# A change to a kernel

A Trainium2 kernel in raw Bass. Each change is traced through the code before it is run; then its result is given, and at the end why.

## The inputs

From the reference program:

~~~python
kernel_name = 'mk_hybrid_d2_jaxref_r8_10b596'
~~~

The reference program's inputs, by name, type and shape:

~~~text
L0_attn_a_x: float32 [1, 2048, 128]
L0_attn_a_W_in: float32 [3072, 128]
L0_attn_a_b_in: float32 [3072]
L0_attn_a_W_out: float32 [128, 1024]
L0_attn_a_b_out: float32 [128]
L0_attn_b_qkv_w: float32 [384, 128]
L0_attn_b_qkv_b: float32 [384]
L0_attn_b_kn_g: float32 [8]
L0_attn_b_kn_b: float32 [8]
L0_attn_b_vn_g: float32 [8]
L0_attn_b_vn_b: float32 [8]
L0_attn_b_temperature: float32 [16, 1, 1]
L0_attn_b_attn_bias: float32 [16, 8, 8]
L0_attn_b_p1_w: float32 [128, 128]
L0_attn_b_p1_b: float32 [128]
L0_attn_b_p2_w: float32 [128, 128]
L0_attn_b_p2_b: float32 [128]
L0_ffn_gate_w1: float32 [128, 128]
L0_ffn_gate_b1: float32 [128]
L0_ffn_gate_w2: float32 [8, 128]
L0_ffn_gate_b2: float32 [8]
L0_ffn_W1: float32 [512, 128]
L0_ffn_b1: float32 [512]
L0_ffn_W2: float32 [128, 512]
L0_ffn_b2: float32 [128]
L0_ffn_TW1: float32 [8, 512, 128]
L0_ffn_Tb1: float32 [8, 512]
L0_ffn_TW2: float32 [8, 128, 512]
L0_ffn_Tb2: float32 [8, 128]
L1_attn_a_Wq: float32 [128, 128]
L1_attn_a_bq: float32 [128]
L1_attn_a_Wk: float32 [128, 128]
L1_attn_a_bk: float32 [128]
L1_attn_a_Wv: float32 [128, 128]
L1_attn_a_bv: float32 [128]
L1_attn_a_Wo: float32 [128, 128]
L1_attn_a_bo: float32 [128]
L1_attn_b_ln_g: float32 [128]
L1_attn_b_ln_b: float32 [128]
L1_attn_b_qkv_w: float32 [384, 128]
L1_attn_b_qkv_b: float32 [384]
L1_attn_b_gate_w: float32 [128, 128]
L1_attn_b_gate_b: float32 [128]
L1_attn_b_proj_w: float32 [128, 128]
L1_attn_b_proj_b: float32 [128]
L1_ffn_W_r: float32 [128, 128]
L1_ffn_W_k: float32 [128, 128]
L1_ffn_W_v: float32 [128, 128]
L1_ffn_mu_r: float32 [128]
L1_ffn_mu_k: float32 [128]
~~~

## The kernel

This version passes the check below. Parts that the changes do not touch are left out, as marked.

~~~python
from contextlib import ExitStack
import numpy as np
import concourse.bass as bass
from concourse import mybir
ALU = mybir.AluOpType
ACT = mybir.ActivationFunctionType
AX_X = mybir.AxisListType.X
F32 = mybir.dt.float32
F32R = mybir.dt.float32r
BF16 = mybir.dt.bfloat16
P = 128
T = 2048
CW = 512
NC = T // CW
NT = T // P
EPS = 1e-5
HEADS = 16
# ... lines 18 to 20 left out
    def sb(self, name, shape, dt=F32):
        return self.stack.enter_context(self.nc.sbuf_tensor(f"{self.prefix}_{name}", shape, dt))
    def ps(self, name, shape, dt=F32):
        return self.stack.enter_context(self.nc.psum_tensor(f"{self.prefix}_{name}", shape, dt))
    def sem(self, name):
        return self.stack.enter_context(self.nc.semaphore(f"{self.prefix}_{name}"))
def chunk(c):
    return slice(c * CW, (c + 1) * CW)
def tile(t):
    return slice(t * P, (t + 1) * P)
class Norm:
    def __init__(self, scope):
        self.mean, self.centred, self.squared, self.var, self.std, self.diag, self.spread, self.out, self.recip = (
            scope.sem(n) for n in ("mean", "centred", "squared", "var", "std", "diag", "spread", "out", "recip"))
        self.runs = 0
def layernorm(nc, norm, const, x, out):
    b = NC * norm.runs
    norm.runs += 1
    with ExitStack() as stack:
        s = Scope(nc, stack, f"ln{norm.runs}")
        cen = s.sb("centred", [P, T])
        sq = s.sb("squared", [P, T])
        std = s.sb("std", [P, NC, 4])
        rstd = s.sb("rstd", [P, NC, 4])
        diag = s.sb("diag", [P, NC, 4, P])
        spread = s.ps("spread", [P, NC, CW])
        var = s.ps("var", [P, NC, CW])
        with nc.Block(no_gpsimd_drain=True) as block:
            @block.tensor
            def _(pe):
                def variances(c):
                    pe.wait_ge(norm.squared, b + c + 1)
                    for j in range(4):
                        last = nc.tensor.matmul(var[:, c, j:j + 1], sq[:, tile(4 * c + j)], const["mean"][:, 0:1],
                                                start=True, stop=True)
                    last.then_inc(norm.var, 1)
                def spread_out(c):
                    pe.wait_ge(norm.diag, b + c + 1)
                    nc.tensor.matmul(spread[:, c], const["ones"][:], diag[:, c].rearrange("p j q -> p (j q)"),
                                     start=True, stop=True).then_inc(norm.spread, 1)
                for c in range(NC):
                    nc.tensor.matmul(spread[:, c], const["mean"][:], x[:, chunk(c)],
                                     start=True, stop=True).then_inc(norm.mean, 1)
                variances(0)
                for c in range(1, NC):
                    variances(c)
                    spread_out(c - 1)
                spread_out(NC - 1)
            @block.scalar
            def _(act):
                def square(c):
                    act.wait_ge(norm.centred, b + c + 1)
                    nc.scalar.activation(sq[:, chunk(c)], cen[:, chunk(c)], ACT.Square).then_inc(norm.squared, 1)
                def root(c):
                    act.wait_ge(norm.var, b + c + 1)
                    nc.scalar.activation(std[:, c], var[:, c, 0:4], ACT.Sqrt, bias=const["eps"][:]).then_inc(norm.std, 1)
                square(0)
                for c in range(1, NC):
                    square(c)
                    root(c - 1)
                root(NC - 1)
            @block.vector
            def _(dve):
                def diagonal(c):
                    dve.wait_ge(norm.std, b + c + 1)
                    nc.vector.reciprocal(rstd[:, c], std[:, c]).then_inc(norm.recip, 1)
                    dve.wait_ge(norm.recip, b + c + 1)
                    nc.vector.tensor_tensor(diag[:, c], const["ident"][:, None, :].broadcast_to([P, 4, P]),
                                            rstd[:, c, :, None].broadcast_to([P, 4, P]),
                                            ALU.mult).then_inc(norm.diag, 1)
                def scale(c):
                    dve.wait_ge(norm.spread, b + c + 1)
                    dve.wait_ge(norm.centred, b + c + 1)
                    nc.vector.tensor_tensor(out[:, chunk(c)], spread[:, c], cen[:, chunk(c)],
                                            ALU.mult).then_inc(norm.out, 1)
                for c in range(NC):
                    dve.wait_ge(norm.mean, b + c + 1)
                    nc.vector.tensor_tensor(cen[:, chunk(c)], x[:, chunk(c)], spread[:, c],
                                            ALU.subtract).then_inc(norm.centred, 1)
                diagonal(0)
                for c in range(1, NC):
                    diagonal(c)
                    scale(c - 1)
# ... lines 104 to 110 stand in the diff
PAIR_COLS = 6 * P
def pair_schedule(following):
    ahead = {}
    def place(c, kts, items):
        for k, item in enumerate(items):
            ahead.setdefault((c, kts[k * len(kts) // len(items)]), []).append(item)
    place(0, range(0, 4), prepare(2))
    place(1, range(0, 4), maxima(2))
    place(1, [4], [TURN[2]])
    place(1, range(4, 8), prepare(3))
    place(2, range(0, 8), maxima(3))
    place(2, [8], [TURN[3]])
    if following:
        place(3, range(4, 8), prepare(0))
        place(3, range(8, 10), maxima(0))
        place(3, range(9, 11), prepare(1))
        place(3, [11], [TURN[0]])
        place(3, range(12, 16), maxima(1)[:8])
    plan = []
    for c in range(NC):
        keys = 4 * c + 4
        for kt in range(keys):
            plan.append(("score", "act", c, kt))
            if kt >= LAG:
                plan.append(("value", None, c, kt - LAG))
            elif c:
                plan.append(("value", None, c - 1, 4 * c + kt - LAG))
            if c and kt == DEN_STEP:
                plan.append(("den", "act", c - 1))
            if c and kt == OUT_STEP:
                plan.append(("out", "dve", c - 1))
            plan += ahead.get((c, kt), [])
    last = [TURN[1]] if following else []
    for item in [("value", None, NC - 1, NT - 2), ("value", None, NC - 1, NT - 1), ("den", "act", NC - 1),
                 ("out", "dve", NC - 1)]:
        plan += last[:2]
        last = last[2:]
        plan.append(item)
    return plan
def prepare(c):
# ... lines 151 to 157 stand in the diff
def added_to(c, kt):
    return (c, kt + 2) if c and kt < 2 else (c, kt)
def last_maximum(c):
    return maxima(c)[-1]
INCREMENTS = {
    "filled": lambda p: 1 if p[1] else 0,
    "dve_read": lambda p: 1 if p[1] == "dve" else 0,
    "act_read": lambda p: 1 if p[1] == "act" else 0,
# ... lines 166 to 172 stand in the diff
    "dve_added": lambda p: 1 if p[0] == "value" and p[3] % 2 == 1 and added_to(*p[2:]) == p[2:] else 0,
    "cleared": lambda p: 1 if p[0] == "value" and p[2:] == (0, 1) else 0,
    "rden_done": lambda p: 1 if p[0] == "den" else 0,
    "y_done": lambda p: 1 if p[0] == "den" else 0,
}
class Section:
    def __init__(self, plan, start, turn=None, i=0):
        self.plan, self.start, self.turn, self.i = plan, start, turn, i
        self.fills = [p for p in plan if p[1]]
        self.scores = [p for p in plan if p[0] == "score"]
    def within(self, i):
        return Section(self.plan, self.start, self.turn, i)
    def before(self, sem):
        return self.start[sem] + (self.i * self.turn[sem] if self.turn else 0)
    def after(self, sem, step, pos=None):
        at = self.plan.index(step) if step in self.plan else None
        if at is None or (pos is not None and at >= pos):
            return self.before(sem)
        return self.before(sem) + sum(INCREMENTS[sem](p) for p in self.plan[:at + 1])
def attention_a(nc, const, x, n, w_pairs, bias_pairs, value_bias, out_bias, trig):
    first_plan = prepare(0) + prepare(1) + maxima(0) + [TURN[0]] + maxima(1) + [TURN[1]]
    loop_plan = pair_schedule(True)
    last_plan = pair_schedule(False)
    per_turn = {sem: sum(inc(p) for p in loop_plan) for sem, inc in INCREMENTS.items()}
    at_loop = {sem: sum(inc(p) for p in first_plan) for sem, inc in INCREMENTS.items()}
    lead = Section(first_plan, {sem: 0 for sem in INCREMENTS})
    body = Section(loop_plan, at_loop, per_turn)
    tail = Section(last_plan, {sem: at_loop[sem] + (PAIRS - 1) * per_turn[sem] for sem in INCREMENTS})
    def run(eng, section_of):
        section_of(lead)
        with eng.Fori(0, PAIRS - 1) as i:
            section_of(body.within(i))
        section_of(tail)
    def first(c, kt):
        return max(0, kt - 4 * c) * P
    with ExitStack() as stack:
        s = Scope(nc, stack, "aa")
        w = s.sb("weights", [P, 5 * P])
        wo = s.sb("out_weights", [P, P])
        bias = s.sb("bias", [P, 4])
        vbias = s.sb("value_bias", [P, P])
        cos, sin = trig[:, 0], trig[:, 1]
        obias = s.sb("out_bias", [P, 1])
        t1 = s.sb("turned", [P, 2, CW])
        t2 = s.sb("straight", [P, 2, CW])
        y = s.sb("rotated", [P, 2, CW])
        q_hi = [s.sb(f"q_hi{h}", [P, T], F32R) for h in range(2)]
        q_lo = [s.sb(f"q_lo{h}", [KD + 1, T], F32R) for h in range(2)]
# ... lines 221 to 227 stand in the diff
        acc_p = s.sb("den_even", [P, 2, 2, CW])
        acc_d = s.sb("den_odd", [P, 2, 2, CW])
        zero = s.sb("zero", [P, 2])
        log_den = s.sb("log_den", [P, CW])
        rden = s.sb("rden", [P, CW])
        yv = s.sb("attended", [P, 2, CW])
        slot = s.ps("slot", [P, SLOTS, 2, CW])
        acc_y = s.ps("acc_y", [P, 2, CW])
        loaded = s.sem("weights_loaded")
        out_loaded = s.sem("out_weights_and_bias_loaded")
        filled = s.sem("slots_filled")
        dve_read = s.sem("slots_read_dve")
        act_read = s.sem("slots_read_act")
        turned = s.sem("rope_turned")
        rotated = s.sem("rope_rotated")
        hi_done = s.sem("hi_written")
        lo_done = s.sem("lo_written")
        max_done = s.sem("max_done")
        row_loaded = s.sem("max_rows_loaded")
        value_done = s.sem("value_products")
        pool_added = s.sem("added_even")
        dve_added = s.sem("added_odd")
        rden_done = s.sem("rden_done")
        y_done = s.sem("attended_done")
        prepared = s.sem("ones_and_zeros_prepared")
        cleared = s.sem("den_odd_cleared")
        x_biased = s.sem("x_biased")
        hi_rows = {0: slice(0, KD), 1: slice(KD, P)}
        def slot_of(sec, p):
            return slot[:, sec.fills.index(p) % SLOTS]
        def probs_of(sec, c, kt):
            return probs[:, sec.scores.index(("score", "act", c, kt)) % PROBS]
        with nc.Block(no_gpsimd_drain=True) as block:
            @block.sync
            def _(sp):
                def load(i):
                    sp.dma_start(w[:], w_pairs[:, bass.ts(i, PAIR_COLS)][:, 0:5 * P]).then_inc(loaded, 16)
                    sp.dma_start(bias[:], bias_pairs[:, bass.ts(i, 4)]).then_inc(loaded, 16)
                    sp.dma_start(vbias[:], value_bias[:, bass.ts(i, P)]).then_inc(loaded, 16)
                def load_out(i):
                    sp.dma_start(wo[:], w_pairs[:, bass.ts(i, PAIR_COLS)][:, 5 * P:]).then_inc(out_loaded, 16)
                load(0)
                sp.dma_start(obias[:], out_bias).then_inc(out_loaded, 16)
                load_out(0)
                def section(sec):
                    for p in sec.plan:
                        if p[0] == "turn":
                            c = p[2]
                            sp.wait_ge(act_read, sec.after("act_read", p))
                            for h in range(2):
                                dst = q_lo[h][KD:KD + 1, chunk(c)].rearrange("o (j q) -> o j q", j=4)
                                sp.dma_start(dst.bitcast(F32), rows[4 * h:4 * h + 4, c % 2, :].bitcast(F32))\
                                    .then_inc(row_loaded, 16)
                        elif p == ("v", "dve", NC - 1) and sec.turn:
                            sp.wait_ge(dve_read, sec.after("dve_read", p))
                            load(sec.i + 1)
                        elif p == ("out", "dve", NC - 1) and sec.turn:
                            sp.wait_ge(filled, sec.after("filled", p))
                            load_out(sec.i + 1)
                run(sp, section)
            @block.tensor
            def _(pe):
                pe.wait_ge(prepared, 3)
                def section(sec):
                    if sec is not lead:
                        pe.wait_ge(dve_read, sec.before("dve_read"))
                        pe.wait_ge(act_read, sec.before("act_read"))
                    for pos, p in enumerate(sec.plan):
                        kind = p[0]
                        if p[1]:
                            no = sec.fills.index(p)
                            if no >= SLOTS:
                                old = sec.fills[no - SLOTS]
                                if old[1] == "dve":
                                    pe.wait_ge(dve_read, sec.after("dve_read", old))
                                else:
                                    pe.wait_ge(act_read, sec.after("act_read", old))
                            sl = slot_of(sec, p)
                        if kind == "rope":
                            _, _, which, c = p
                            if c == 0 and which == 1:
                                pe.wait_ge(loaded, 48 if sec is lead else (sec.i + 2) * 48)
                            for b in range(2):
                                last = nc.tensor.matmul(sl[:, b], w[:, tile(2 * which + b)], n[:, chunk(c)],
                                                        start=True, stop=True)
                        elif kind == "v":
                            c = p[2]
                            for j in range(4):
# ... lines 316 to 334 stand in the diff
                            last = nc.tensor.transpose(sl[0:8, 0, 0:P], mx[:, c].rearrange("p h j -> p (h j)"),
                                                       const["ident"][:])
                        elif kind == "score":
                            _, _, c, kt = p
                            if kt == 0:
                                pe.wait_ge(row_loaded, sec.after("row_loaded", TURN[c], pos))
                                pe.wait_ge(lo_done, sec.after("lo_done", ("lo", None, 0, c), pos))
                            a = first(c, kt)
                            q0 = c * CW + a
                            m = CW - a
                            diagonal = kt >= 4 * c
                            for h in range(2):
                                nc.tensor.matmul(sl[:, h, a:], k_st[h][:, tile(kt)], q_hi[h][:, q0:q0 + m],
                                                 start=True, stop=False)
                                last = nc.tensor.matmul(sl[:, h, a:], k_one[h][:, tile(kt)], q_lo[h][:, q0:q0 + m],
                                                        start=False, stop=not diagonal)
                                if diagonal:
                                    last = nc.tensor.matmul(sl[:, h, a:a + P], const["ident_bf"][:],
                                                            const["mask_k"][:], start=False, stop=True)
                        elif kind == "value":
                            _, _, c, kt = p
                            pe.wait_ge(act_read, sec.after("act_read", ("score", "act", c, kt)))
                            if kt == 0:
                                pe.wait_ge(y_done, sec.after("y_done", ("den", "act", (c - 2) % NC), pos))
                            if kt == 4 * c:
                                pe.wait_ge(dve_read, sec.after("dve_read", ("v", "dve", c), pos))
                            a = first(c, kt)
                            for h in range(2):
                                last = nc.tensor.matmul(acc_y[KD * h:KD * h + KD, c % 2, a:],
                                                        v[:, kt, KD * h:KD * h + KD], probs_of(sec, c, kt)[:, h, a:],
                                                        start=(kt == 0), stop=(kt == 4 * c + 3))
                            last.then_inc(value_done, 1)
                        elif kind == "den":
                            c = p[2]
                            pe.wait_ge(pool_added, sec.after("pool_added", ("value", None, c, 4 * c + 2)))
                            pe.wait_ge(dve_added, sec.after("dve_added", ("value", None, c, 4 * c + 3)))
                            if c == 0:
                                pe.wait_ge(cleared, sec.after("cleared", ("value", None, 0, 1)))
                            for h in range(2):
                                o = sl[KD * h:KD * h + KD, 0]
                                nc.tensor.matmul(o, const["ones"][:, 0:KD], acc_p[:, c % 2, h], start=True, stop=False)
                                last = nc.tensor.matmul(o, const["ones"][:, 0:KD], acc_d[:, c % 2, h],
                                                        start=False, stop=True)
                        elif kind == "out":
                            c = p[2]
                            if c == 0:
                                pe.wait_ge(out_loaded, 16 + ((sec.i if sec.turn else PAIRS - 1) + 1) * 16)
                            pe.wait_ge(y_done, sec.after("y_done", ("den", "act", c)))
                            last = nc.tensor.matmul(sl[:, 0], wo[:], yv[:, c % 2], start=True, stop=True)
                        if p[1]:
                            last.then_inc(filled, 1)
                run(pe, section)
            @block.scalar
            def _(act):
                nc.scalar.preload_act_table_set("natural_log_exp_and_others")
                def section(sec):
                    for pos, p in enumerate(sec.plan):
                        if p[0] == "hi":
                            _, _, which, c = p
                            act.wait_ge(rotated, sec.after("rotated", ("rope", "dve", which, c)))
                            for h in range(2):
                                src = y[KD * h:KD * h + KD, which]
                                if which == 0:
                                    outs = (q_hi[h][0:KD, chunk(c)], q_hi[h][KD:P, chunk(c)])
                                else:
                                    outs = (k_st[h][hi_rows[h], chunk(c)], k_one[h][0:KD, chunk(c)])
                                for o in outs:
                                    nc.scalar.activation(o, src, ACT.Copy).then_inc(hi_done, 1)
                        if p[1] != "act":
                            continue
                        sl = slot_of(sec, p)
                        if p[0] == "turn":
                            c = p[2]
                            act.wait_ge(filled, sec.after("filled", p))
                            if sec is not lead:
                                act.wait_ge(row_loaded, sec.after("row_loaded", TURN[(c - 2) % NC], pos))
                            nc.scalar.activation(rows[:, c % 2], sl[0:8, 0, 0:P], ACT.Copy,
                                                 scale=-1.0).then_inc(act_read, 1)
                        elif p[0] == "den":
                            act.wait_ge(filled, sec.after("filled", p))
                            nc.scalar.activation(log_den[:], sl[:, 0], ACT.Ln).then_inc(act_read, 1)
# ... lines 416 to 418 left out
                        else:
# ... lines 420 to 433 left out
                            nc.scalar.activation(probs_of(sec, c, kt)[:, :, a:], sl[:, :, a:], ACT.Exp,
# ... lines 435 to 437 left out
            def _(pool):
                nc.gpsimd.memset(zero[:], 0.0).then_inc(prepared, 1)
                pool.wait_ge(prepared, 3)
                def section(sec):
                    adds, subtractions = sec.before("pool_added"), sec.before("lo_done")
                    for pos, p in enumerate(sec.plan):
# ... lines 444 to 451 left out
                            dst = acc_p[:, c % 2, :, a:]
                            if kt == 0 or (c and kt == 2):
                                pool.wait_ge(filled, sec.after("filled", ("den", "act", (c - 2) % NC), pos))
                            if kt == 0:
                                nc.gpsimd.tensor_tensor(dst, src, zero[:, :, None].broadcast_to([P, 2, CW]),
                                                        ALU.add).then_inc(pool_added, 1)
                            elif c and kt == 2:
                                nc.gpsimd.tensor_tensor(dst, probs_of(sec, c, 0), src,
                                                        ALU.add).then_inc(pool_added, 1)
                            else:
                                nc.gpsimd.tensor_tensor(dst, dst, src, ALU.add).then_inc(pool_added, 1)
                        elif p[0] == "lo":
                            _, _, which, c = p
                            pool.wait_ge(pool_added, adds)
                            for h in range(2):
                                pool.wait_ge(lo_done, subtractions)
                                subtractions = sec.after("lo_done", p) - 1 + h
                                pool.wait_ge(hi_done, sec.after("hi_done", ("hi", None, which, c)))
                                if which == 0:
                                    r = slice(KD * h, KD * h + KD)
                                    src_hi, o = q_hi[h][r, chunk(c)], q_lo[h][0:KD, chunk(c)]
                                else:
                                    src_hi, o = k_st[h][hi_rows[h], chunk(c)], k_st[h][hi_rows[1 - h], chunk(c)]
                                nc.gpsimd.tensor_tensor(o, y[KD * h:KD * h + KD, which], src_hi.bitcast(F32),
                                                        ALU.subtract).then_inc(lo_done, 1)
                run(pool, section)
            @block.vector
            def _(dve):
                for h in range(2):
                    nc.vector.memset(k_one[h][KD:KD + 1, :].bitcast(F32), 1.0).then_inc(prepared, 1)
                dve.wait_ge(out_loaded, 32)
                def section(sec):
                    def add(p, pos):
                        _, _, c, kt = p
                        dve.wait_ge(act_read, sec.after("act_read", ("score", "act", c, kt)))
                        dve.wait_ge(dve_added, sec.after("dve_added", p) - 1)
                        a = first(c, kt)
                        src = probs_of(sec, c, kt)[:, :, a:]
                        dst = acc_d[:, c % 2, :, a:]
                        if kt == 1:
                            nc.vector.memset(acc_d[:, c % 2, :, 0:a], 0.0).then_inc(cleared, 1)
                            nc.vector.tensor_copy(dst, src).then_inc(dve_added, 1)
                        elif kt == 3 and c:
                            dve.wait_ge(filled, sec.after("filled", ("den", "act", (c - 2) % NC), pos))
                            nc.vector.tensor_tensor(dst, probs_of(sec, c, 1), src, ALU.add).then_inc(dve_added, 1)
                        else:
                            nc.vector.tensor_tensor(dst, dst, src, ALU.add).then_inc(dve_added, 1)
                    for pos, p in enumerate(sec.plan):
                        kind = p[0]
                        if INCREMENTS["dve_added"](p):
                            add(p, pos)
                        if kind == "den":
                            c = p[2]
                            dve.wait_ge(rden_done, sec.after("rden_done", p))
                            dve.wait_ge(value_done, sec.after("value_done", ("value", None, c, 4 * c + 3)))
                            nc.vector.tensor_tensor(yv[:, c % 2], acc_y[:, c % 2], rden[:],
                                                    ALU.mult).then_inc(y_done, 1)
                        if p[1] != "dve":
                            continue
                        sl = slot_of(sec, p)
                        if kind == "rope":
                            _, _, which, c = p
                            if c == 0 and which == 1:
                                dve.wait_ge(loaded, 48 if sec is lead else (sec.i + 2) * 48)
                            dve.wait_ge(filled, sec.after("filled", p))
                            nc.vector.scalar_tensor_tensor(t1[:, which], sl[:, 1], bias[:, 2 * which + 1:2 * which + 2],
                                                           cos[:, chunk(c)], ALU.add, ALU.mult).then_inc(turned, 1)
                            nc.vector.scalar_tensor_tensor(t2[:, which], sl[:, 0], bias[:, 2 * which:2 * which + 1],
                                                           sin[:, chunk(c)], ALU.add, ALU.mult).then_inc(dve_read, 1)
                            dve.wait_ge(turned, sec.after("rotated", p))
                            dve.wait_ge(dve_read, sec.after("dve_read", p))
                            if not (sec is lead and c == 0):
                                dve.wait_ge(hi_done, sec.after("hi_done", ("hi", None, which, (c - 1) % NC), pos))
                                dve.wait_ge(lo_done, sec.after("lo_done", ("lo", None, which, (c - 1) % NC), pos))
                            nc.vector.tensor_tensor(y[:, which], t1[:, which], t2[:, which],
                                                    ALU.add).then_inc(rotated, 1)
                        elif kind == "v":
                            c = p[2]
                            dve.wait_ge(filled, sec.after("filled", p))
                            nc.vector.tensor_tensor(v[:, 4 * c:4 * c + 4], sl[:, 0].rearrange("p (t e) -> p t e", e=P),
# ... lines 532 to 548 stand in the diff
                            c = p[2]
                            dve.wait_ge(filled, sec.after("filled", p))
                            nc.vector.tensor_tensor(x[:, chunk(c)], sl[:, 0], x[:, chunk(c)],
                                                    ALU.add).then_inc(dve_read, 1)
                run(dve, section)
                dve.wait_ge(dve_read, tail.after("dve_read", ("out", "dve", NC - 1)))
                nc.vector.tensor_scalar(x[:], x[:], obias[:, 0:1], None, ALU.add).then_inc(x_biased, 1)
HD = P // HEADS
PARTS = 3
TERMS = [(0, 0), (0, 1), (1, 0), (0, 2), (2, 0), (1, 1)]
KROWS = len(TERMS) * HD
PAIRS_H = HEADS // 2
QUADS = HEADS // 4
GROUPS = NT * NC
def head_at(pos):
    return pos // 4 + 4 * (pos % 4)
def project_narrow(nc, n, wq, wk, wv, bq, bk, bv, q_stack, q_cleared, scratch, k_scratch, v_scratch):
    with ExitStack() as stack:
        s = Scope(nc, stack, "ph")
        full = s.sb("full", [P, 2, T])
        rest = s.sb("rest", [P, 2, T])
        parts = s.sb("parts", [P, 2, PARTS, T], BF16)
        v_pad = s.sb("values_padded", [P, NT, HEADS, 32])
        acc = s.ps("acc", [P, 8, CW])
        v_cleared = s.sem("v_cleared")
        v_stored = s.sem("v_stored")
        projected = s.sem("projected")
        full_done = s.sem("full_done")
        hi_done = s.sem("hi_done")
        rest_done = s.sem("rest_done")
        mid_done = s.sem("mid_done")
        lo_done = s.sem("lo_done")
        v_read = s.sem("v_read")
        stored = [s.sem(f"part{j}_stored") for j in range(PARTS)]
        stacked = [s.sem(f"{name}_stacked") for name in ("q", "k")]
        items = [(w, c) for c in range(NC) for w in range(2)]
        def stack_rows(eng, w, j):
            eng.wait_ge(stored[j], 32)
            src = scratch[w, j].rearrange("(pair par d) x -> par d pair x", par=2, d=HD)
            for t, term in enumerate(TERMS):
                if term[w] == j:
                    for par in range(2):
                        r = slice(64 * par + HD * t, 64 * par + HD * t + HD)
                        dst = q_stack[r] if w == 0 else k_scratch[par][HD * t:HD * t + HD]
                        eng.dma_start(dst, src[par]).then_inc(stacked[w], 16)
        with nc.Block(no_gpsimd_drain=True) as block:
            @block.tensor
            def _(pe):
                for i, (w, c) in enumerate(items):
                    nc.tensor.matmul(acc[:, i], (wq, wk)[w], n[:, chunk(c)], start=True,
                                     stop=True).then_inc(projected, 1)
                for g in range(4):
                    pe.wait_ge(full_done, g + 1)
                    for j in range(4):
                        last = nc.tensor.matmul(acc[:, g, tile(j)], n[:, tile(4 * g + j)], wv, start=True, stop=True)
                    last.then_inc(projected, 1)
            @block.vector
            def _(dve):
                for i, (w, c) in enumerate(items):
                    dve.wait_ge(projected, i + 1)
                    nc.vector.tensor_scalar(full[:, w, chunk(c)], acc[:, i], (bq, bk)[w], None,
                                            ALU.add).then_inc(full_done, 1)
                for i, (w, c) in enumerate(items):
                    dve.wait_ge(full_done, i + 1)
                    dve.wait_ge(hi_done, i + 1)
                    nc.vector.tensor_tensor(rest[:, w, chunk(c)], full[:, w, chunk(c)], parts[:, w, 0, chunk(c)],
                                            ALU.subtract).then_inc(rest_done, 1)
                for i, (w, c) in enumerate(items):
                    dve.wait_ge(rest_done, i + 1)
                    dve.wait_ge(mid_done, i + 1)
                    nc.vector.tensor_tensor(parts[:, w, 2, chunk(c)], rest[:, w, chunk(c)], parts[:, w, 1, chunk(c)],
                                            ALU.subtract).then_inc(lo_done, 1)
                dve.wait_ge(v_cleared, 1)
                for g in range(4):
                    dve.wait_ge(projected, 8 + g + 1)
                    for r in range(QUADS):
                        src = acc[:, g].rearrange("p (t j r d) -> p t j r d", t=4, j=4, r=4)[:, :, :, r]
                        shift = bv.rearrange("p (j r d) -> p j r d", j=4, r=4)[:, None, :, r].broadcast_to([P, 4, 4, HD])
                        nc.vector.tensor_tensor(v_pad[:, 4 * g:4 * g + 4, 4 * r:4 * r + 4, HD * r:HD * r + HD], src, shift,
                                                ALU.add).then_inc(v_read, 1)
# ... lines 629 to 654 left out
def softmax_over_heads(nc, const, x, att, q_stack, k_scratch, v_scratch, w_out, b_out):
# ... lines 656 to 658 left out
    SLOTS = 3
# ... lines 660 to 672 left out
    with ExitStack() as stack:
# ... lines 674 to 677 left out
        mx = s.sb("maxima", [P, 2, CW], BF16)
        ex = s.sb("exps", [P, 2, HEADS, CW])
        part = s.sb("part_sums", [P, 8, CW])
# ... lines 681 to 705 left out
        with nc.Block(no_gpsimd_drain=True) as block:
# ... lines 707 to 738 left out
            def _(pe):
                def fill(kind, g, j):
# ... lines 741 to 747 left out
                    sl = slot[:, no % SLOTS]
                    maxima_first = kind == "E" and j % 2 == 0
                    def less_maxima():
                        for e in range(2):
                            last = nc.tensor.matmul(sl[:, e], const["neg_ident_bf"][:], mx[:, g % 2],
                                                    start=maxima_first, stop=not maxima_first)
                        return last
                    def scores():
                        for e in range(2):
                            h = head_at(first_of(j) + 4 * e)
                            rows = slice(64 * e, 64 * e + KROWS)
                            last = nc.tensor.matmul(sl[:, e], k_tile[rows, g % K_BUFS, h],
# ... lines 760 to 786 left out
                def sum_up(g):
# ... lines 788 to 791 left out
                    for i in range(4):
                        last = nc.tensor.matmul(total[:], const["ident"][:], part[:, i], start=(i == 0), stop=(i == 3))
# ... lines 794 to 865 left out
            def _(dve):
                nc.vector.memset(k_tile[:], 0.0).then_inc(cleared, 1)
                def maxima(g):
# ... lines 869 to 872 left out
                    for k, m in enumerate((8, 4, 2, 1)):
                        if k:
                            dve.wait_ge(tree, 4 * g + k)
                        o = r[:, 0:m] if m > 1 else mx[:, g % 2:g % 2 + 1]
                        nc.vector.tensor_tensor(o, r[:, 0:m], r[:, m:2 * m], ALU.max).then_inc(tree, 1)
                def add_heads(g):
# ... lines 879 to 881 left out
                    for half in range(2):
                        dve.wait_ge(read, number["E", g, HALF * half + HALF - 1] + 1)
                        nc.vector.tensor_tensor(part[:, 4 * half:4 * half + 4], ex[:, b, 8 * half:8 * half + 4],
                                                ex[:, b, 8 * half + 4:8 * half + 8], ALU.add).then_inc(added, 1)
                    dve.wait_ge(added, ADDS * g + 2)
                    nc.vector.tensor_tensor(part[:, 0:4], part[:, 0:4], part[:, 4:8], ALU.add).then_inc(added, 1)
# ... lines 888 to 907 left out
def modulated_ffn(nc, const, x, n, w, vec):
    with ExitStack() as stack:
        s = Scope(nc, stack, f"ff{const['ffn_runs']}")
        const["ffn_runs"] += 1
# ... lines 912 to 934 left out
        with nc.Block(no_gpsimd_drain=True) as block:
# ... lines 936 to 982 left out
            def _(dve):
                dve.wait_ge(summed, NC)
                nc.vector.tensor_reduce(rmean[:, 0:1], rsum[:], AX_X, ALU.add).then_inc(averaged, 1)
# ... lines 986 to 988 left out
                nc.vector.tensor_scalar(spread[:], const["ones"][:], rmean[:, 1:2], None, ALU.mult).then_inc(averaged, 1)
# ... lines 990 to 995 left out
                nc.vector.tensor_reduce(mb[:], tmp[:], AX_X, ALU.add).then_inc(mixed_b, 1)
# ... lines 997 to 1015 left out
        self.runs = 0
def mix_ffn(nc, mix, const, x, n, w, mu):
# ... lines 1018 to 1022 left out
        old = s.sb("before", [P, 2, T])
# ... lines 1024 to 1076 left out
def channel_attention(nc, const, x, n, w, vec):
    with ExitStack() as stack:
# ... lines 1079 to 1111 left out
        with nc.Block(no_gpsimd_drain=True) as block:
# ... lines 1113 to 1143 left out
            def _(act):
                for half in range(2):
# ... lines 1146 to 1149 left out
                    nc.scalar.activation(std[:, t], var[:, t], ACT.Sqrt, bias=const["eps"][:],
# ... lines 1151 to 1155 left out
            def _(dve):
# ... lines 1157 to 1169 left out
                for half in range(2):
                    t = slice(HALF * half, HALF * half + HALF)
                    b = STEPS * half
                    nc.vector.tensor_reduce(mean[:, t], kv[:, t], AX_X, ALU.add).then_inc(step, 1)
# ... lines 1174 to 1178 left out
                    nc.vector.tensor_reduce(var[:, t], sq[:, t], AX_X, ALU.add).then_inc(step, 1)
# ... lines 1180 to 1207 left out
def gated_projections(nc, const, n, xn, w, vec, q, k, v_ext):
    with ExitStack() as stack:
# ... lines 1210 to 1235 left out
        with nc.Block(no_gpsimd_drain=True) as block:
            @block.tensor
            def _(pe):
                for c in range(NC):
                    nc.tensor.matmul(ps[:, c], w["gate"], n[:, chunk(c)], start=True, stop=True).then_inc(gate_ps, 1)
                for c in range(NC):
                    pe.wait_ge(gated, c + 1)
                    nc.tensor.matmul(ps[:, c], const["mean"][:], gate[:, chunk(c)], start=True, stop=True).then_inc(mean_ps, 1)
# ... lines 1244 to 1294 left out
def linear_attention(nc, const, x, q, k, v_ext, w, vec):
    with ExitStack() as stack:
# ... lines 1297 to 1336 left out
        with nc.Block(no_gpsimd_drain=True) as block:
# ... lines 1338 to 1355 left out
            def _(pe):
                pe.wait_ge(cleared, 1)
                def emit(step, base):
                    if has(step, base, 1):
# ... lines 1360 to 1369 left out
                        nc.tensor.transpose(kt_ps[:, 0:P], k_tile[:, b], const["ident"][:]).then_inc(turned, 1)
# ... lines 1371 to 1390 left out
                nc.tensor.matmul(st_ps[:, 0:2 * P], const["zero_bf"], const["zero_bf2"], start=True, stop=False,
# ... lines 1392 to 1397 left out
            def _(act):
                def emit(step, base):
                    if has(step, base, 0):
# ... lines 1401 to 1403 left out
                        nc.scalar.activation(nd[:, 1, bass.ts(t, P)], nd_ps[:, b, tile(1)], ACT.Identity,
                                             bias=const["eps"][:]).then_inc(nd_out, 1)
# ... lines 1406 to 1413 left out
            def _(dve):
# ... lines 1415 to 1422 left out
                def emit(step, base):
                    if has(step, base, 2):
                        spread_q(base + step + 2, step % 2)
                    if has(step, base, 1):
# ... lines 1427 to 1430 left out
                        nc.vector.tensor_tensor(prod[:, b], qk[:].rearrange("p g (h q) -> p (g h) q", h=4),
                                                const["causal"][:, None, :].broadcast_to([P, HEADS, P]),
# ... lines 1433 to 1453 left out
        self.tiles = {k: scope.sb(f"w_{k}", list(dram[k].shape), dram[k].dtype) for k in names}
# ... lines 1455 to 1466 left out
CONST_NAMES = ("mean", "ones", "ident", "eps", "causal", "ident_bf", "neg_ident_bf", "mask_q", "mask_k", "zeros_bf")
def build(nc, dram, out):
# ... lines 1469 to 1471 left out
    with ExitStack() as stack:
# ... lines 1473 to 1481 left out
        consts = Loads(nc, s, dram, CONST_NAMES, "const")
# ... lines 1483 to 1571 left out
def shape_constants():
# ... lines 1573 to 1582 left out
    return {
        "mean": np.full((P, P), 1.0 / P, f), "ones": np.ones((P, P), f), "ident": np.eye(P, dtype=f),
        "eps": np.full((P, 1), EPS, f), "causal": np.triu(np.ones((P, P), f)),
        "ident_bf": np.eye(P).astype(b), "neg_ident_bf": (-np.eye(P)).astype(b),
        "mask_q": np.triu(np.full((P, P), masked), 1).astype(b), "mask_k": np.tril(np.full((P, P), masked), -1).astype(b),
# ... lines 1588 to 1592 left out
def lay_out(a):
# ... lines 1594 to 1601 left out
    swap = np.arange(hw).reshape(HEADS, 2, KD // 2)[:, ::-1].reshape(-1)
    pairs, biases = [], []
    for p in range(PAIRS):
        r = slice(P * p, P * p + P)
        qk = [(w[o:o + hw][i], b[o:o + hw][i]) for o in (0, hw) for i in (np.arange(hw)[r], swap[r])]
# ... lines 1607 to 1651 left out
~~~

## The check

Each version is built for the chip and then run in the instruction-level simulator with its race detector on. The run must end, and the outputs must be finite and agree with the reference within bounds. A version can fail by a data race, a semaphore race, a deadlock, NaN or inf, wrong values, a read of memory that it has not written, or a refusal by the build. The simulator fills memory that was never written with NaN and refuses most reads of bytes that still belong to an earlier tile.

## Change 1, to the kernel above

~~~diff
--- before.py
+++ after.py
@@ -104,7 +104,6 @@
                 scale(NC - 1)
 KD = 64
 PAIRS = HEADS * KD // P
-MAX_W = 2 * CW
 SLOTS = 3
 PROBS = 5
 LAG = 2
@@ -151,7 +150,7 @@
     return [("rope", "dve", 1, c), ("rope", "dve", 0, c), ("v", "dve", c), ("hi", None, 1, c), ("hi", None, 0, c),
             ("lo", None, 1, c), ("lo", None, 0, c)]
 def maxima(c):
-    return [("max", "dve", h, qt, g) for qt in range(4 * c, 4 * c + 4) for h in range(2) for g in range(qt // 8 + 1)]
+    return [("max", "dve", qt, g) for qt in range(4 * c, 4 * c + 4) for g in range(c + 1)]
 DEN_STEP = LAG
 OUT_STEP = LAG + 1
 TURN = [("turn", "act", c) for c in range(NC)]
@@ -166,7 +165,7 @@
     "rotated": lambda p: 1 if p[0] == "rope" else 0,
     "hi_done": lambda p: 4 if p[0] == "hi" else 0,
     "lo_done": lambda p: 2 if p[0] == "lo" else 0,
-    "max_done": lambda p: 1 if p[0] == "max" and p == last_maximum(p[3] // 4) else 0,
+    "max_done": lambda p: 1 if p[0] == "max" and p == last_maximum(p[2] // 4) else 0,
     "row_loaded": lambda p: 32 if p[0] == "turn" else 0,
     "value_done": lambda p: 1 if p[0] == "value" else 0,
     "pool_added": lambda p: 1 if p[0] == "value" and p[3] % 2 == 0 and added_to(*p[2:]) == p[2:] else 0,
@@ -221,7 +220,7 @@
         k_st = [s.sb(f"k_stack{h}", [P, T], F32R) for h in range(2)]
         k_one = [s.sb(f"k_one{h}", [KD + 1, T], F32R) for h in range(2)]
         v = s.sb("values", [P, NT, P])
-        part = s.sb("part_max", [P, NC, 2, 4, 2])
+        part = s.sb("part_max", [P, NC, 2, 4, NC])
         mx = s.sb("maxima", [P, NC, 2, 4])
         rows = s.sb("max_rows", [8, 2, P], F32R)
         probs = s.sb("probs", [P, PROBS, 2, CW])
@@ -316,19 +315,21 @@
                                 last = nc.tensor.matmul(sl[:, 0, tile(j)], n[:, tile(4 * c + j)],
                                                         w[:, tile(4)], start=True, stop=True)
                         elif kind == "max":
-                            _, _, h, qt, g = p
+                            _, _, qt, g = p
                             if p == maxima(qt // 4)[0]:
                                 pe.wait_ge(hi_done, sec.after("hi_done", ("hi", None, 0, qt // 4), pos))
-                            keys = min(MAX_W, (qt + 1) * P - g * MAX_W)
-                            for b in range((keys + CW - 1) // CW):
-                                m = min(CW, keys - b * CW)
-                                k0 = g * MAX_W + b * CW
-                                diagonal = k0 + m == (qt + 1) * P
-                                last = nc.tensor.matmul(sl[:, b, 0:m], q_hi[h][hi_rows[h], tile(qt)], k_st[h][hi_rows[h], k0:k0 + m],
-                                                        start=True, stop=not diagonal)
-                                if diagonal:
-                                    last = nc.tensor.matmul(sl[:, b, m - P:m], const["ident_bf"][:],
-                                                            const["mask_q"][:], start=False, stop=True)
+                            k0 = g * CW
+                            m = min(CW, (qt + 1) * P - k0)
+                            diagonal = k0 + m == (qt + 1) * P
+                            for h in range(2):
+                                last = nc.tensor.matmul(sl[:, h, 0:m], q_hi[h][hi_rows[h], tile(qt)],
+                                                        k_st[h][hi_rows[h], k0:k0 + m], start=True, stop=not diagonal)
+                            if diagonal:
+                                for swap in range(2):
+                                    for h in range(2):
+                                        r = hi_rows[h ^ swap]
+                                        last = nc.tensor.matmul(sl[:, h, m - P:m], const["ident_bf"][r],
+                                                                const["mask_q"][r], start=False, stop=swap == 1)
                         elif kind == "turn":
                             c = p[2]
                             pe.wait_ge(max_done, sec.after("max_done", last_maximum(c), pos))
@@ -532,17 +533,17 @@
                                                     vbias[:, None, :].broadcast_to([P, 4, P]),
                                                     ALU.add).then_inc(dve_read, 1)
                         elif kind == "max":
-                            _, _, h, qt, g = p
+                            _, _, qt, g = p
                             c, j = qt // 4, qt % 4
-                            keys = min(MAX_W, (qt + 1) * P - g * MAX_W)
+                            keys = min(CW, (qt + 1) * P - g * CW)
                             dve.wait_ge(filled, sec.after("filled", p))
-                            o = part[:, c, h, j, g:g + 1] if c >= 2 else mx[:, c, h, j:j + 1]
-                            nc.vector.tensor_reduce(o, sl.rearrange("p b m -> p (b m)")[:, 0:keys], AX_X,
-                                                    ALU.max).then_inc(dve_read, 1)
+                            o = part[:, c, :, j, g:g + 1] if c else mx[:, c, :, j:j + 1]
+                            nc.vector.tensor_reduce(o, sl[:, :, 0:keys], AX_X, ALU.max).then_inc(dve_read, 1)
                             if p == last_maximum(c):
                                 dve.wait_ge(dve_read, sec.after("dve_read", p))
-                                if c >= 2:
-                                    nc.vector.tensor_reduce(mx[:, c], part[:, c], AX_X, ALU.max).then_inc(max_done, 1)
+                                if c:
+                                    nc.vector.tensor_reduce(mx[:, c], part[:, c, :, :, 0:c + 1], AX_X,
+                                                            ALU.max).then_inc(max_done, 1)
                                 else:
                                     dve.sem_inc(max_done, 1)
                         elif kind == "out":
~~~

### Trace

Step 1, the hunks in order.
- Hunk 1 drops `MAX_W`.
- Hunk 2 makes a `max` item `(qt, g)` with `g in range(c + 1)`, so one item carries both heads and at most 512 keys.
- Hunk 3 moves the chunk lookup of `max_done` from `p[3]` to `p[2]`.
- Hunk 4 widens `part` to `[P, NC, 2, 4, NC]`.
- Hunk 5 (PE) puts head h in bank h of a slot and splits the diagonal mask into two 64-row matmuls per head.
- Hunk 6 (DVE) reduces both banks at once and sends c = 1 through `part` as well.

Step 2, item counts. Old `maxima` lengths were 8, 8, 16, 16 for c = 0..3; the new ones are 4, 8, 12, 16. `place` spreads any list by `k * len(kts) // len(items)`: twelve items over `range(0, 4)` give three per step, and four over `range(8, 10)` give two per step. Does `maxima(1)[:8]` cut anything off? The new c = 1 list is 4 × 2 = 8 items, so all are placed and `last_maximum(1)`, which is `("max","dve",7,1)`, is in the loop plan. For c = 0 the last is `(3,0)`, for c = 2 `(11,2)`, for c = 3 `(15,3)`. With `p[2] // 4` these map to 0, 1, 2, 3, so `max_done` still counts one per chunk and four per turn. DVE raises it once per chunk, by `sem_inc` for c = 0 and by the final reduce otherwise. The counts agree.

Step 3, slots and deadlock. The number of fills per section changes, and `slot_of` takes the index within the section modulo 3. If a section's total is not a multiple of 3, could the next section's first fill hit an unread slot? PE opens each non-lead section with `pe.wait_ge(dve_read, sec.before("dve_read"))` and the same for `act_read`; all fills of the section before are read by then. Within a section, fill `no` waits for the read of `no - SLOTS`. Both sides derive their numbers from the same plan, and every engine follows plan order, so fewer items in that order create no cycle. `PROBS` depends on scores only: 4 + 8 + 12 + 16 = 40 per turn, a multiple of 5, untouched.

Step 4, operands of the main matmul. For qt = 0, g = 0: k0 = 0, m = 128, diagonal. For qt = 6: g = 0 gives m = min(512, 896) = 512, k0 + m = 512 against 896, so no mask; g = 1 gives m = 896 − 512 = 384, diagonal. For qt = 15: g = 0..2 give 512 undivided, g = 3 gives 512 with k0 + m = 2048, diagonal. Every m is at least 128 and at most 512, so one output stays within one bank. Only g = c is diagonal, and its last 128 columns are `m - P:m`. The keys up to qt are covered once each.
The first item of a chunk, `(4c, 0)`, waits on `hi_done` for `("hi", None, 0, c)`; the `which = 1` item precedes it in `prepare`, so this covers q and k for both heads. `hi_rows[h]` is read, while `lo` writes `k_st[h][hi_rows[1 - h]]`, disjoint rows.

Step 5, the mask values. Does a 64-row product add the right thing? With `r = 0:64`, `ident_bf[r]` is [64, 128] and `mask_q[r]` [64, 128]: output rows 0..63 get their mask rows and rows 64..127 get zero. The other half does the reverse. `masked` multiplies zeros, so it must be finite; the earlier full product multiplied the same entries by the same zeros. For h = 0 the rows are `hi_rows[0]`, then `hi_rows[1]`; for h = 1 `hi_rows[1]`, then `hi_rows[0]`. Each bank receives both halves exactly once, with `start=False`, and `stop` set on the second. Each bank has one `start=True`, and the bits cleared belong to that bank only. Both operands of each product start at the same partition, 0 or 64, which the tile-position rule of the Trainium skill's TensorE page requires.

Step 6, bank access by row tiles. The PSUM page of the Trainium skill warns that TensorE writes from different row tiles into one bank × quadrant at once collide. On a diagonal item the PE order is: main rows 0 → bank 0, main rows 64 → bank 1, mask rows 0 → bank 0, mask rows 64 → bank 1, then mask rows 64 → bank 0, mask rows 0 → bank 1. Can the fifth overlap the third in bank 0? The fifth uses rows 64 and must stream after the fourth, which uses the same rows. The fourth starts after the third and both stream 128 columns, so the third's stream ends no later. The sixth starts no earlier than the fifth, therefore after the fourth's stream. The TensorE page states that matmuls start and complete in program order. Under those facts the swap order keeps two row tiles out of one bank at a time. No semaphore separates them, however, so a checker that demands a wait here would object; this is a remaining doubt, not a demonstrated race.

Step 7, the `filled` increment. It sits on the last matmul only: h = 1 main, or swap = 1, h = 1. DVE now reads both banks after it. The same in-order completion makes one increment on the last tile sound, so bank 0 is complete too.

Step 8, the DVE reduce. Input `sl[:, :, 0:keys]` is [P, 2, keys]; `o` is `part[:, c, :, j, g:g+1]`, [P, 2, 1], or `mx[:, 0, :, j:j+1]`, also [P, 2, 1]. Two results per partition for two rows; the kernel already writes a `[P, 1]` output for a `[P, keys]` input and `[P, 2, 4]` for `[P, 2, 4, 2]`, so both forms of output occur. It is one PSUM input and an fp32 SBUF output, legal for VectorE. `keys` equals PE's m, so no unwritten column is read.

Step 9, coverage of `part`. For c = 1 the final reduce reads `part[:, 1, :, :, 0:2]`; j = 0..3 with g = 0, 1 for both heads are all written. For c = 3 it is 0:4, all written. The unwritten tail g > c is never read. Before the final reduce stands `dve.wait_ge(dve_read, sec.after("dve_read", p))`, which includes p itself, so the read follows every write on the engine's pipeline.

Step 10, reuse across pairs. Could `mx[:, c]` be rewritten while the previous pair's transpose reads it? DVE first waits `filled` for a later fill than that turn; PE completes in order, so the transpose has finished. `part[:, c]` is read and rewritten by DVE alone, with the later `filled` waits and many reductions between. This holds for c = 1, which now joins the `part` path.

Step 11, space and names. `part` grows from 256 to 512 bytes per partition, small. No printed use of `MAX_W` is left; the hidden lines cannot be checked for one. `swap`, `r` and `k0` are locals of PE's `section`.

Step 12, weighing. Counts, coverage, values and waits all agree. The riskiest new access is the mask half of one row tile landing in a bank the other row tile has just written; the fourth matmul's occupation of rows 64 and program-order completion close it. A small chance remains of a bank-conflict report or an objection to the [P, 2, 1] output. The forecast is a pass.

Verdict before the run: it passes the check (chance of passing: 73 in 100).

### Result

The version failed with a data race.

~~~text
PsumBankConflict: PSUM bank conflict (core 0): PE WRITE(aa_slot) and the earlier PE WRITE(aa_slot) both use PSUM bank 0, partitions 0-31, and nothing orders them: the earlier instruction is PE instruction #43 and engine PE is only synchronized with PE instructions through #34. PSUM collision: two Tensor Engine matmuls from different row tiles (stationary operands at SBUF partitions 0 and 64, tiling mode 64x128) write the same PSUM bank quadrant (partitions 0-127 and 0-127) without ordering. The PE array runs different row tiles of one tiling mode concurrently; on trn2 this is NRT error 1004 (PSUM_COLLISION) at 4 or more fp32 columns per matmul and silently wrong sums at 1-2 columns.
Prior Instruction I-375 :  PE Matmult out=[dt.float32@aa_slot_set:[[3072, 128], [1, 128]]] in=[dt.bfloat16@net_w_mask_q_set:[[128, 64], [1, 128]], dt.bfloat16@net_w_ident_bf_set:[[128, 64], [1, 128]]] start_tensor_calc=False stop_tensor_calc=False tile_size=(64, 128) tile_position=(0, 0) 
Current Instruction I-377 :  PE Matmult out=[dt.float32@aa_slot_set:[[3072, 128], [1, 128]]] in=[dt.bfloat16@net_w_mask_q_set+8192:[[128, 64], [1, 128]], dt.bfloat16@net_w_ident_bf_set+8192:[[128, 64], [1, 128]]] start_tensor_calc=False stop_tensor_calc=True tile_size=(64, 128) tile_position=(64, 0) 
~~~

## Trying a fix

Step 6 found this pair: I-375, its third matmul, and I-377, its fifth, write bank 0 of `aa_slot` from row tiles at 0 and 64. Queue order is not enough. The mask needs one full 128-row product per head, the form the passing version used after 64-row products.

~~~diff
--- before.py
+++ after.py
@@ -326,9 +326,7 @@
                                                         k_st[h][hi_rows[h], k0:k0 + m], start=True, stop=not diagonal)
                             if diagonal:
-                                for swap in range(2):
-                                    for h in range(2):
-                                        r = hi_rows[h ^ swap]
-                                        last = nc.tensor.matmul(sl[:, h, m - P:m], const["ident_bf"][r],
-                                                                const["mask_q"][r], start=False, stop=swap == 1)
+                                for h in range(2):
+                                    last = nc.tensor.matmul(sl[:, h, m - P:m], const["ident_bf"][:],
+                                                            const["mask_q"][:], start=False, stop=True)
                         elif kind == "turn":
                             c = p[2]
~~~

Each bank now gets 64-row products from one row tile only, then a full-height mask, a sequence the passing version already ran for both heads. Values and the last `filled` increment stay right. Slot reuse waits for the read. The remaining risk is a second fault hidden so far, in the two-bank reduce, its [P, 2, 1] output, or the new `part` path for c = 1; the counts recounted in the trace make that small. Chance of passing: 90 in 100.

The patched version passed the check.

The run confirms that the full-height mask product removes the conflict and brings no second fault; the patched version was not run on a chip. The patch cures the fault. It gives up the mask's split into 64-row halves, and any overlap between row tiles there. "The mask needs one full 128-row product per head" is too strong: a wait between the two halves in one bank would also order them. The two-head items, the two-bank reduce and the `part` path for c = 1 stay.

## Why change 1 failed

The deciding rule is on the Trainium skill's PSUM page: different row tiles may not access one bank at the same time, and software must synchronize them. Before the change, `const["ident_bf"][:]` spanned all four row groups, so no second 64-row tile wrote a bank within an item.

A chip can be exposed: the PSUM page measured error 1004 at four or more columns per matmul for such pairs, and these are 128 wide. Whether this exact interleaving overlaps in time on a chip was not measured.

The trace in hindsight. Step 6 found the exact pair and closed it wrongly. It argued that "the swap order keeps two row tiles out of one bank at a time", from the fourth matmul holding rows 64 and from matmuls that "start and complete in program order". Ordered starts and ends do not exclude overlap: the TensorE page shows matmuls of different row tiles running concurrently, about 4 ns apart at start, and drains overlapping the next fill. That the third's PSUM writes end before the fifth's begin was assumed from stream times. The step saw the missing semaphore and called it a doubt; step 12 repeated the closure.

Step 10 stands: every fill adds one to `filled` when it completes, so a wait that counts a later fill also counts the transpose that read `mx`. The second doubt, the [P, 2, 1] reduce output, is settled for this check: it stands in the patched version, which passed.

To carry over. When matmuls from different row tiles of one tiling mode write the same quadrant of a PSUM bank, accumulating or not, look for a wait between the tiles' writes; in-order start and completion on the TensorE queue, or an interleaving with another bank, does not order them.
